# A change to a kernel

A Trainium2 kernel in raw Bass. Each change is traced through the code before it is run; then its result is given, and at the end why.

## The inputs

The reference program's inputs, by name, type and shape:

~~~text
x: float32 [1250, 512]
src: int32 [41250]
dst: int32 [41250]
edge_attr_4: float32 [41250, 4]
edge_attr_8: float32 [41250, 8]
L0_gnn_W_up0: float32 [128, 128]
L0_gnn_W_up1: float32 [128, 128]
L0_gnn_W_mlp1: float32 [8, 64]
L0_gnn_W_mlp2: float32 [64, 64]
L0_gnn_W_mlp3: float32 [64, 64]
L0_gnn_W_mlp4: float32 [64, 512]
L0_gnn_W_out0: float32 [256, 128]
L0_gnn_W_out1: float32 [256, 128]
L0_mix_Wq: float32 [512, 512]
L0_mix_bq: float32 [512]
L0_mix_Wk: float32 [512, 512]
L0_mix_bk: float32 [512]
L0_mix_Wv: float32 [512, 512]
L0_mix_bv: float32 [512]
L0_mix_Wl: float32 [512, 512]
L0_mix_bl: float32 [512]
L0_ffn_ln_g: float32 [512]
L0_ffn_ln_b: float32 [512]
L0_ffn_w_r: float32 [8, 512]
L0_ffn_b_r: float32 [8]
L0_ffn_W1: float32 [8, 512, 2048]
L0_ffn_b1: float32 [8, 2048]
L0_ffn_W2: float32 [8, 2048, 512]
L0_ffn_b2: float32 [8, 512]
L1_gnn_W1: float32 [512, 1024]
L1_gnn_b1: float32 [1024]
L1_gnn_W2: float32 [1024, 512]
L1_gnn_b2: float32 [512]
L1_mix_w_qkv: float32 [512, 1536]
L1_mix_w_out: float32 [512, 512]
L1_mix_b_out: float32 [512]
L1_mix_ln_scale: float32 [512]
L1_ffn_router_w: float32 [11, 512]
L1_ffn_W1: float32 [6, 512, 341]
L1_ffn_b1: float32 [6, 341]
L1_ffn_W2: float32 [6, 341, 512]
L1_ffn_b2: float32 [6, 512]
~~~

## The kernel

This version passes the check below. Parts that the changes do not touch are left out, as marked.

~~~python
import math
from contextlib import ExitStack
import concourse.bass as bass
from concourse import mybir
P = 128
F32 = mybir.dt.float32
BF16 = mybir.dt.bfloat16
F16 = mybir.dt.float16
F32R = mybir.dt.float32r
I32 = mybir.dt.int32
ALU = mybir.AluOpType
ACT = mybir.ActivationFunctionType
# ... lines 13 to 19 left out
        self.turn, self.used, self.at = 0, [0] * banks, {}
# ... lines 21 to 31 left out
def graph_block_kernel(nc, A, out):
    N, D = A["x"].shape
    E = A["src"].shape[0]
    NT = -(-N // P)
    NP = NT * P
    C = D // P
    MUL = A["L0_gnn_W_up0"].shape[0]
    HID = A["L0_gnn_W_mlp2"].shape[0]
    R = A["edge_attr_8"].shape[1]
    Y = A["edge_attr_4"].shape[1]
    J = 4
    U = J * P
    UNITS = -(-E // U)
    FULL = E // U
    RING = 2
    TURN_UNITS = 4
    TURNS = -(-UNITS // TURN_UNITS)
    EPAD = TURNS * TURN_UNITS * U
    XPAD = EPAD // J
    REC = 8
    REC_UNITS = TURNS * TURN_UNITS
    GRAIN, BLOCK, GROUP = 32, 28, 16
    NB = -(-N // BLOCK)
    assert NB % 2 == 1 and (NB - 1) * BLOCK + GRAIN <= NP
    HALVES = 4
    EU = HALVES * 2 * P
    EDGE_UNITS = -(-(E + GROUP) // EU)
    assert (E // GROUP + 1) * GROUP + EU <= EPAD
    GROUP_COLS = -(-(-(-E // GROUP)) // P)
# ... lines 61 to 63 left out
    QUANTITIES = 10
# ... lines 65 to 69 left out
    with ctx:
# ... lines 71 to 77 left out
        edge_in = dram("edge_in", (EPAD, R))
        edge_hidden = dram("edge_hidden", (J // 2, 2, HID, XPAD))
        edge_records = dram("edge_records", (EPAD, REC))
        msg_dram = dram("msg_dram", (NB * BLOCK, QUANTITIES * MUL))
        ident = sb("ident", [P, P])
# ... lines 83 to 87 left out
        zeros16 = sb("zeros16", [P, D], BF16)
# ... lines 89 to 139 left out
        msg_rows = big_b[:, 0:NT * QUANTITIES * MUL].rearrange("p (t d) -> p t d", d=QUANTITIES * MUL)
        msg_first = xn_T[:, :, :].rearrange("p c n -> p (c n)")[:, 2 * D:2 * D + MSG_FIRST * QUANTITIES * MUL]\
            .rearrange("p (t d) -> p t d", d=QUANTITIES * MUL)
        with ExitStack() as overlay:
            def sb_r(name, shape):
                return overlay.enter_context(nc.sbuf_tensor(name, shape, F32R))
            H3_OUT = RING * 2 * TURN_UNITS * P
# ... lines 147 to 173 left out
        w_up = sb("w_up", [P, 2, MUL])
        bq_col = sb("bq_col", [P, C])
        gw1_hi = [over(f"gw1_hi{a}", a * D, [P, C, P]) for a in range(2)]
        b_row = {n: sb(f"{n}_row", [P, D]) for n in ("bk", "bv", "bl")}
# ... lines 178 to 180 left out
        w_mlp4 = sb("w_mlp4", [P, 4 * MUL])
        w_out = sb("w_out", [P, 2, 2, MUL])
        dst_int = sb("dst_int", [P, UNITS, J], I32)
        src_int = sb("src_int", [P, UNITS, J], I32)
        PER_ROW = EPAD // P
        FULL_ROWS, REST = E // PER_ROW, E % PER_ROW
        assert PER_ROW == GROUP_COLS * GROUP and REST
        edge_y = spare_b[:, 0:PER_ROW * Y]
# ... lines 189 to 205 left out
        record_space = Space(spare_b[:, PER_ROW * Y:])
        src_low = record_space.take(PER_ROW).bitcast(I32)
        src_f = record_space.take(PER_ROW)
        w_mlp1 = record_space.take(2 * 2 * 2 * HID).rearrange("p (w q m) -> p w q m", w=2, q=2)
        records = big_a[:, NT * D + C * D:2 * NT * D][:, 0:PER_ROW * REC].rearrange("p (e k) -> p e k", k=REC)
# ... lines 211 to 215 left out
        ea_slot = [mlp_space.take(TURN_UNITS * J * R).rearrange("p (u k) -> p u k", u=TURN_UNITS) for a in range(RING)]
        ea_T = [mlp_space.take(P) for a in range(RING)]
        mlp_space2 = Space(big_b[:, RING * 4 * TURN_UNITS * P:3 * C * D])
        h_slot = [mlp_space2.take(2 * TURN_UNITS * P).rearrange("p (k x) -> p k x", k=2) for a in range(RING)]
        h3_slot = [wide[:, H3_OUT + q * P:H3_OUT + (q + 1) * P] for q in range(HALVES)]
        h3_out = [wide[:, a * 2 * TURN_UNITS * P:(a + 1) * 2 * TURN_UNITS * P].rearrange("p (q x) -> p q x", q=2) for a in range(RING)]
        edge_space = Space(big_b[:, 0:RING * 4 * TURN_UNITS * P])
# ... lines 223 to 226 left out
        hot = [edge_space2.take(2 * GRAIN).rearrange("p (j n) -> p j n", j=2) for q in range(HALVES)]
        hot_y = [edge_space2.take(2 * Y * GRAIN).rearrange("p (j y n) -> p j y n", j=2, y=Y) for q in range(HALVES)]
# ... lines 229 to 234 left out
        src_ids = first_space.take(PER_ROW).bitcast(I32)
# ... lines 236 to 241 left out
        halves = [slice(0, HID), slice(HID, 2 * HID)]
# ... lines 243 to 264 left out
        for n in range(ALONE, TURNS + 1):
# ... lines 266 to 288 left out
        loads = {}
# ... lines 290 to 292 left out
        for n in ("x", "x_rest", "w_up", "Wk", "Wv", "Wl", "Wq", "mix_b", "mlp", "w_out", "dst_groups",
                  "edge_tables", "edge_in", "messages", "messages_rest"):
            load_sem(n)
        consts_ready = sem("consts_ready")
        ident_zeroed = sem("ident_zeroed")
        padding_ready = sem("padding_ready")
# ... lines 299 to 349 left out
        ident16 = sb("ident16", [P, P], BF16)
# ... lines 351 to 357 left out
        expert_b2 = w_mlp4[0:EX, :]
# ... lines 359 to 393 left out
        hx_rows = msg_rows[:, :, 0:D]
# ... lines 395 to 569 left out
        second_loaded = [sem(f"second_loaded{g}") for g in range(NT // 2)]
        k_max_ready = sem("k_max_ready")
        k_scale_ready = sem("k_scale_ready")
        q_exp = sem("q_exp")
        q_ready = sem("q_ready")
        mean_ready = sem("mean_ready")
        last_scale_ready = sem("last_scale_ready")
        route_exp = sem("route_exp")
        route_weighted = sem("route_weighted")
        sw2_ready = sem("sw2_ready")
        shid_split = sem("shid_split")
        sw2_hi_ready = sem("sw2_hi_ready")
        sw2_split = sem("sw2_split")
        sw2_used = sem("sw2_used")
        def partitions(n, largest):
            if n == 0:
                yield ()
            for part in range(min(n, largest), 0, -1):
                for rest in partitions(n - part, part):
                    yield (part, *rest)
        block = ctx.enter_context(nc.Block())
        def bank(key):
            return psum[:, ring.at[key][0], :]
        def claim(pe, key):
            b, n = ring.at[key]
            if n:
                pe.wait_ge(bank_free[b], n)
            return psum[:, b, :], bank_full[b]
        def filled(eng, key):
            b, n = ring.at[key]
            eng.wait_ge(bank_full[b], n + 1)
            return psum[:, b, :], bank_free[b]
        def drained(eng, key):
            b, n = ring.at[key]
            eng.wait_ge(bank_free[b], n + 1)
        def block_units(eng, b):
            return eng.value_load(span[0:1, 1, bass.ds(b, 1)], min_val=1, max_val=EDGE_UNITS)
        def expert_bounds(eng, i):
            return [eng.value_load(first_tile_int[0:1, bass.ds(2 * i + k, 1)], min_val=min(k, 1), max_val=TILES - (k < 2))
                    for k in range(3)]
        def step_counter(eng, name):
            step = eng.alloc_register(name)
            eng.reg_mov(step, 0)
            return step
        def next_step(eng, step):
            eng.reg_add(step, step, 1)
            return eng.snap(step, min_val=1, max_val=NB * EDGE_UNITS)
        tile_cols = [slice(t * P, t * P + P) for t in range(NT)]
        comp = [slice(0, MUL)] + [slice(MUL + m, D, 3) for m in range(3)]
        PAD_ROW = D // 2 // R
        PADS = [pad for pad in ((E, (EPAD - E) // PAD_ROW, PAD_ROW), (EPAD - (EPAD - E) % PAD_ROW, 1, (EPAD - E) % PAD_ROW))
                if pad[1] * pad[2]]
        PAD_DMAS = len(PADS)
        assert (EPAD - E) // PAD_ROW <= P
# ... lines 624 to 629 stand in the diff
                    row = (u * J + j) * R
                    eng.dma_start(w_mlp1[row:row + R, u % 2, j // 2, HID * (j % 2):HID * (j % 2) + HID], A["L0_gnn_W_mlp1"])\
                        .then_inc(loads["mlp"], 16)
            half = halves[part]
            eng.dma_start(w_mlp2[half, half], A["L0_gnn_W_mlp2"]).then_inc(loads["mlp"], 16)
            eng.dma_start(w_mlp3[half, half], A["L0_gnn_W_mlp3"]).then_inc(loads["mlp"], 16)
        @block.sync
        def _(sp):
            sp.wait_ge(padding_ready, 1)
            mlp_loads(sp, 0)
            sp.wait_ge(padding_ready, 2)
            for name, t0, t1 in (("x", 0, NT // 2), ("x_rest", NT // 2, NT - 1)):
                sp.dma_start(x_rows[:, t0:t1, :], A["x"][t0 * P:t1 * P, :].rearrange("(t p) d -> p t d", p=P))\
                    .then_inc(loads[name], 16)
# ... lines 644 to 675 stand in the diff
            hidden_cols = edge_hidden.rearrange("q h c x -> (h c) q x")
            for n in range(TURNS):
                a = n % RING
# ... lines 679 to 684 stand in the diff
                    sp.dma_start(sender_table.rearrange("(t p) d -> p t d", p=P), sender_rows).then_inc(sender_stored, 16)
                if n == 13:
                    sp.wait_ge(sender_stored, 16)
                    sp.dma_start(w_rows["Wq"], A["L0_mix_Wq"].rearrange("(c p) d -> p c d", p=P)).then_inc(loads["Wq"], 16)
                if n == 17:
                    sp.wait_ge(records_ready, 1)
                    sp.dma_start(edge_records.rearrange("(p e) k -> p (e k)", p=P), records.rearrange("p e k -> p (e k)"))\
                        .then_inc(records_stored, 16)
                if n == 19:
                    sp.wait_ge(span_ready, 1)
                    sp.wait_ge(records_stored, 16)
                    first = sp.value_load(span[0:1, 0, 0:1], min_val=0, max_val=XPAD - P)
# ... lines 697 to 703 stand in the diff
                sp.wait_ge(weights_done, s * 4 + q + 1)
                sp.sem_inc(loop_entered, 1)
                sp.dma_start(h3_slot[q], edge_hidden[q % 2, :, :, x].rearrange("h c x -> (h c) x"))\
                    .then_inc(half_loaded[q], 16)
            def record_load(q, s, x):
                sp.wait_ge(gathered[q], s * 32)
                sp.sem_inc(loop_entered, 1)
                sp.wait_ge(hot_y_ready, s * 4 + q + 1)
                sp.wait_ge(hot_low_ready, s * 4 + q + 1)
                sp.wait_ge(step_ready, s * 4 + q + 1)
                sp.sem_inc(loop_entered, 1)
                sp.dma_start(record[q].rearrange("p j k -> p (j k)"),
                             record_rows[x, record_cols(q)]).then_inc(record_loaded[q], 16)
            for a in range(RING):
                sp.wait_ge(h3_stored[a], len(range(a, TURNS, RING)) * 16)
            step = step_counter(sp, "sp_step")
            at = sp.alloc_register("sp_at")
            with sp.Fori(0, NB) as b:
                first = sp.value_load(span[0:1, 0, bass.ds(b, 1)], min_val=0, max_val=XPAD - P)
                sp.reg_mov(at, first)
                with sp.Fori(0, block_units(sp, b)) as u:
                    s = next_step(sp, step)
                    for c in range(2):
                        x0 = sp.snap(at, min_val=0, max_val=XPAD - P)
                        for q in (2 * c, 2 * c + 1):
                            hidden_load(q, s, bass.ds(x0, P))
                            record_load(q, s, bass.ds(x0, P))
                        sp.reg_add(at, at, P)
            s = next_step(sp, step)
            for q in range(2):
                hidden_load(q, s, slice(0, P))
                record_load(q, s, slice(0, P))
            sp.wait_ge(padding_ready, 4)
            for t in range(NT):
                if t == MSG_FIRST:
                    sp.wait_ge(msg_flushed, NB + 2)
                last_block = min((t * P + P - 1) // BLOCK, NB - 1)
                for k in range(2):
                    sp.wait_ge(msg_stored[k], 64 * (1 + (last_block + 2 - k) // 2))
                sp.dma_start((msg_rows if t >= MSG_FIRST else msg_first)[0:rows(t), t, :], msg_dram[t * P:t * P + rows(t), :])\
                    .then_inc(loads["messages_rest" if t >= MSG_FIRST else "messages"], 16)
            sp.wait_ge(adj_turned, NB + 4)
            sp.dma_start(adj_dram, adj_T).then_inc(adj_stored, 16)
            def spread(dst, name, what):
                sp.dma_start(dst, A[name].rearrange("(a d) -> a d", a=1).to_broadcast([P, A[name].shape[0]]))\
                    .then_inc(loads[what], 16)
            filled(sp, ("routersT",))
            sp.dma_start(expert_b2[:, :], A["L0_ffn_b2"]).then_inc(loads["expert_b2"], 16)
            sp.wait_ge(padding_ready, 5)
            sp.dma_start(bias_rows[0:HC, :], A["L1_gnn_b1"].rearrange("(c f) -> c f", f=P)).then_inc(loads["biases"], 16)
            flat_b1 = A["L1_ffn_b1"].rearrange("e f -> (e f)")
            sp.dma_start(bias_rows[HC:HC + SC - 1, :], flat_b1[0:(SC - 1) * P].rearrange("(c f) -> c f", f=P))\
                .then_inc(loads["biases"], 16)
            sp.dma_start(bias_rows[HC + SC - 1:HC + SC, 0:hidden_rows(SC - 1)],
                         flat_b1[(SC - 1) * P:SE * SF].rearrange("(c f) -> c f", c=1)).then_inc(loads["biases"], 16)
            def expert_weights(a, e, part):
                if part in (1, "1 first", "1 last"):
                    src = A["L0_ffn_W1"][bass.ds(e, 1), :, :] if not isinstance(e, int) else A["L0_ffn_W1"][e:e + 1, :, :]
                    src = src.rearrange("e (c p) f -> p (e c) f", p=P)
                    if part != "1 last":
                        sp.dma_start(ew1[a][:, 0:C // 2, :], src[:, 0:C // 2, :]).then_inc(ew1_loaded[a], 16)
                    if part != "1 first":
                        sp.dma_start(ew1[a][:, C // 2:, :], src[:, C // 2:, :]).then_inc(ew1_loaded[a], 16)
                else:
                    src = A["L0_ffn_W2"][bass.ds(e, 1), :, :] if not isinstance(e, int) else A["L0_ffn_W2"][e:e + 1, :, :]
                    src = src.rearrange("e (c p) d -> p (e c) d", p=P)
                    if part != "hi":
                        sp.dma_start(ew2_lo[a], src[:, 0:HALF, :]).then_inc(ew2_loaded[a], 16)
                    if part != "lo":
                        sp.dma_start(ew2_hi[a], src[:, HALF:FC, :]).then_inc(ew2_loaded[a], 16)
            sp.wait_ge(adj_stored, 16)
            sp.wait_ge(consts_ready, 4 + NT - 1)
# ... lines 776 to 813 left out
            spread(b_row["bk"][:, :], "L1_mix_b_out", "b_out")
            spread(b_row["bv"][:, :], "L1_mix_ln_scale", "b_out")
# ... lines 816 to 830 left out
            r = hidden_rows(SC - 1)
            sp.dma_start(sw2[SC - 1][0:r, :], flat_w2[(SC - 1) * P:(SC - 1) * P + r, :]).then_inc(loads["sw2"], 16)
            filled(sp, ("lastT", NT - 1))
            sp.dma_start(grid(big_a, SHID_END, SW2_FIRST, D), full_chunks[:, 0:SW2_FIRST, :]).then_inc(loads["sw2"], 16)
            for t in range(NT):
                drained(sp, ("down", t))
                sp.dma_start(out[t * P:t * P + rows(t), :], x_rows[0:rows(t), t, :]).then_inc(out_stored, 16)
            sp.wait_ge(out_stored, 16 * NT)
        @block.gpsimd
        def _(pool):
            nc.gpsimd.memset(w_mlp1, 0.0)
            nc.gpsimd.memset(w_mlp2[:, :], 0.0)
            nc.gpsimd.memset(w_mlp3[:, :], 0.0).then_inc(padding_ready, 1)
            nc.gpsimd.memset(ident[:, :], 0.0).then_inc(ident_zeroed, 1)
            nc.gpsimd.memset(x_rows[:, NT - 1, :], 0.0).then_inc(padding_ready, 1)
            def edge_inputs(n):
                if n >= RING:
                    pool.wait_ge(ea_transposed, n + 1)
                rows_of = A["edge_attr_8"]
                if n == TURNS - 1:
                    pool.wait_ge(loads["edge_in"], 16 * (1 + PAD_DMAS))
                    rows_of = edge_in
                at = n * TURN_UNITS * U
                pool.dma_start(ea_slot[n % RING][:, :, :], rows_of[at:at + TURN_UNITS * U, :]
                               .rearrange("(u p j) r -> p u (j r)", p=P, j=J)).then_inc(ea_loaded[n % RING], 16)
            for n in range(RING):
                edge_inputs(n)
            pool.wait_ge(ident_zeroed, 1)
            nc.gpsimd.affine_select(out=ident[:, :], in_=ident[:, :], compare_op=ALU.not_equal, fill=1.0, base=0,
                                    pattern=[[-1, P]], channel_multiplier=1).then_inc(consts_ready, 1)
            nc.gpsimd.memset(zeros16[:, :], 0.0).then_inc(padding_ready, 1)
            nc.gpsimd.iota(iota_nodes[:, :], [[1, NP]], base=0, channel_multiplier=0,
                           allow_small_or_imprecise_dtypes=True)
            nc.gpsimd.iota(block_lo[:, :], [[P, NT]], base=0, channel_multiplier=0,
                           allow_small_or_imprecise_dtypes=True)
            nc.gpsimd.iota(block_base, [[BLOCK, NB]], base=0, channel_multiplier=0, allow_small_or_imprecise_dtypes=True)
            nc.gpsimd.iota(group_id, [[1, GROUP_COLS]], base=0, channel_multiplier=GROUP_COLS,
                           allow_small_or_imprecise_dtypes=True)
            nc.gpsimd.iota(node_steps, [[FAR, NT], [1, STEPS]], base=-1, channel_multiplier=0,
                           allow_small_or_imprecise_dtypes=True)
            nc.gpsimd.memset(dst_groups, 2 ** 20)
            nc.gpsimd.iota(unit_id[:, :], [[0, 1]], base=0, channel_multiplier=1,
                           allow_small_or_imprecise_dtypes=True)
            nc.gpsimd.memset(kv_T[:, :, :], 0.0)
            nc.gpsimd.memset(src_ids, 0)
            nc.gpsimd.memset(ones_col[:, :], 1.0)
            nc.gpsimd.memset(edge_y, 0.0).then_inc(consts_ready, 1)
            pool.wait_ge(consts_ready, 2)
            per_row = GROUP_COLS * GROUP
            pool.dma_start(dst_groups[0:E // per_row, :], A["dst"][0:E // per_row * per_row].rearrange("(p k) -> p k", k=per_row))\
                .then_inc(loads["dst_groups"], 16)
            rest = E % per_row
            if rest:
                pool.dma_start(dst_groups[E // per_row:E // per_row + 1, 0:rest], A["dst"][E - rest:E].rearrange("(p k) -> p k", p=1))\
                    .then_inc(loads["dst_groups"], 16)
            nc.gpsimd.iota(hidden_id[:, :], [[P, SC]], base=0, channel_multiplier=1, allow_small_or_imprecise_dtypes=True)
            nc.gpsimd.tensor_scalar(real_row[:, :], unit_id[:, :], float(rows(NT - 1)), None, ALU.is_lt)
            nc.gpsimd.tensor_copy(ident16[:, :], ident[:, :]).then_inc(consts_ready, 1)
            for n in range(RING, TURNS):
                edge_inputs(n)
                if n == 10:
                    pool.wait_ge(reach_ready, 1)
                    nc.gpsimd.partition_all_reduce(reach_all, reach, P, RMAX).then_inc(reach_max_ready, 1)
            pool.wait_ge(sender_stored, 16)
            pool.wait_ge(span_ready, 1)
            def gather(q, indices):
                for j in range(2):
                    nc.gpsimd.indirect_dma_start(
                        out=sent[q][:, j, :], out_offset=None, in_=sender_table,
                        in_offset=bass.IndirectOffsetOnAxis(ap=indices[j], axis=0),
                        bounds_check=NP - 1, oob_is_err=False).then_inc(gathered[q], 16)
            def record_senders(q):
                return [record[q][:, j, REC - 1:REC].bitcast(I32) for j in range(2)]
            pool.wait_ge(first_records_loaded, 32)
            for q in range(HALVES):
                gather(q, [src_ids[:, j:j + 1] for j in range(2)])
            pool.sem_inc(hot_y_ready, 8)
            for q in range(2):
                pool.wait_ge(gathered[q], 32)
# ... lines 910 to 916 stand in the diff
                with pool.Fori(0, block_units(pool, b)) as u:
                    s = next_step(pool, step)
                    for q in range(HALVES):
                        ahead = (q + 2) % HALVES
                        pool.wait_ge(hot_low_ready, s * 4 + q + 5)
                        pool.wait_ge(scatter_done, s * 4 + q + 1)
                        pool.sem_inc(loop_entered, 1)
                        nc.gpsimd.tensor_tensor(hot_y[q], hot[q].unsqueeze(2).to_broadcast([P, 2, Y, GRAIN]),
                                                record[q][:, :, 0:Y].unsqueeze(3).to_broadcast([P, 2, Y, GRAIN]), ALU.mult)\
                            .then_inc(hot_y_ready, 1)
                        pool.wait_ge(record_loaded[ahead], s * 16 + (q + 2) // HALVES * 16)
                        pool.wait_ge(products_done, s * 4 + q + 3)
                        pool.sem_inc(loop_entered, 1)
                        gather(ahead, record_senders(ahead))
            nc.gpsimd.memset(bias_rows, 0.0).then_inc(padding_ready, 1)
            nc.gpsimd.memset(part_weights, 0.0)
            nc.gpsimd.memset(before_me, 0.0).then_inc(ident_zeroed, 1)
            pool.wait_ge(ident_zeroed, 2)
            for i, parts in enumerate(partitions(SE, SE)):
                for j, part in enumerate(parts):
                    nc.gpsimd.memset(part_weights[:, j, i:i + 1], part / SE)
            nc.gpsimd.affine_select(out=before_me, in_=before_me, compare_op=ALU.is_ge, fill=1.0, base=0,
                                    pattern=[[-1, P]], channel_multiplier=1).then_inc(consts_ready, 1)
            pool.wait_ge(adj_turned, NB + 4)
            for a in range(1, NT):
                nc.gpsimd.tensor_tensor(adj_sum, adj_T[:, 0, :] if a == 1 else adj_sum, adj_T[:, a, :], ALU.add).then_inc(consts_ready, 1)
                pool.wait_ge(consts_ready, 4 + a)
            pool.wait_ge(slots_ready, 1)
            pool.wait_ge(ln_ready[2], NT)
            pool.wait_ge(tokens_zeroed, 16 * len(zero_tiles))
            for k, scattered in enumerate((first_rows_scattered, second_rows_scattered)):
                for t in range(NT):
                    r = rows(t)
                    nc.gpsimd.indirect_dma_start(
                        out=tokens_sorted, out_offset=bass.IndirectOffsetOnAxis(ap=slot_int[0:r, k, t:t + 1], axis=0),
                        in_=hx_rows[0:r, t, :], in_offset=None,
                        bounds_check=(TILES + 2) * P - 1, oob_is_err=False).then_inc(scattered, 16)
                pool.wait_ge(scattered, 16 * NT)
                if k == 0:
                    pool.dma_start(tile_rows, tokens_sorted[0:P, :]).then_inc(tile_loaded, 16)
            pool.wait_ge(tile_transposed, 1)
            pool.dma_start(tile_rows, tokens_sorted[P:2 * P, :]).then_inc(tile_loaded, 16)
            pool.wait_ge(tokens_zeroed, 16 * len(zero_tiles))
            count = pool.value_load(first_tile_int[0:1, EX:EX + 1], min_val=EX, max_val=TILES)
            last = pool.value_load(first_tile_int[0:1, EX - 1:EX], min_val=EX - 1, max_val=TILES - 1)
            def tiles(start, end):
                with pool.Fori(start, end) as t:
                    pool.wait_ge(tile_transposed, t + 2)
                    pool.sem_inc(loop_entered, 1)
                    pool.dma_start(tile_rows, tokens_sorted[bass.ds(t * P + 2 * P, P), :]).then_inc(tile_loaded, 16)
                    pool.wait_ge(tile_out_ready, t + 2)
                    pool.sem_inc(loop_entered, 1)
                    pool.dma_start(mixed_sorted[bass.ds(t * P, P), :], tile_out).then_inc(tile_stored, 16)
# ... lines 970 to 983 left out
        def _(act):
# ... lines 985 to 987 left out
            act.wait_ge(padding_ready, 1)
            mlp_loads(act, 1)
            def front(steps):
                for key, k, n in [piece for step in steps for piece in step]:
# ... lines 992 to 1007 left out
                    if key[0] == "kvT":
                        act.wait_ge(consts_ready, 2)
# ... lines 1010 to 1014 left out
            def silu(layer, n):
                if not 0 <= n < TURNS:
# ... lines 1017 to 1023 left out
                scale = R ** -0.5 if layer == 0 else SILU_2MOM * HID ** -0.5
                nc.scalar.activation(dst, layer_banks(n), ACT.Silu, scale=scale).then_inc(silu_done[layer], 1)
            for n in range(TURNS + 1):
# ... lines 1027 to 1035 left out
            def spread(dst, name, what):
                act.dma_start(dst, A[name].rearrange("(a d) -> a d", a=1).to_broadcast([P, A[name].shape[0]]))\
                    .then_inc(loads[what], 16)
            def router_loads():
# ... lines 1040 to 1049 left out
                spread(b_row["bl"][:, :], "L1_gnn_b2", "router_bias")
            act.wait_ge(span_ready, 1)
            act.wait_ge(layer_done[0], TURNS)
# ... lines 1053 to 1063 left out
            def block_steps_of(b, k):
                act.wait_ge(block_steps_ready, b + 1)
                act.sem_inc(loop_entered, 1)
                with act.Fori(0, act.snap(units, min_val=1, max_val=EDGE_UNITS)) as u:
                    s = next_step(act, step)
                    for q in range(HALVES):
                        act.wait_ge(record_loaded[q], s * 16)
                        act.wait_ge(scatter_done, s * 4 + q + 1)
                        for j in range(2):
                            last = nc.scalar.activation(hot_step[q][:, j, :, :], block_steps[k], ACT.Sign, bias=record[q][:, j, Y + 1:Y + 2])
# ... lines 1074 to 1082 left out
            def block_store(b, k):
# ... lines 1084 to 1086 left out
                for g, n in enumerate((3, 2, 2, 3)):
                    act.dma_start(msg_dram[bass.ds(b * BLOCK, BLOCK), at * MUL:(at + n) * MUL],
                                  msg_stage[k][g * GRAIN:g * GRAIN + BLOCK, 0:n * MUL]).then_inc(msg_stored[k], 16)
# ... lines 1090 to 1120 left out
            alpha = SILU_2MOM * HID ** -0.5 * (2 * MUL) ** -0.5 / AVG_NUM_NEIGHBORS
# ... lines 1122 to 1337 left out
        def _(dve):
# ... lines 1339 to 1362 left out
            def by_group(x):
                return x.unsqueeze(1).to_broadcast([P, NB, GROUP_COLS])
            def by_block(x):
                return x.unsqueeze(2).to_broadcast([P, NB, GROUP_COLS])
            def spans(part):
                if part == 0:
                    dve.wait_ge(loads["dst_groups"], 16 * (1 + (E % (GROUP_COLS * GROUP) > 0)))
                    dve.wait_ge(consts_ready, 2)
# ... lines 1371 to 1385 left out
                if part == 3:
                    dve.wait_ge(reach_max_ready, 1)
                    settle(nc.vector.tensor_scalar(span_f[:, 0, :], reach_all[0:1, 0:NB], -1.0, float(SPAN_GROUPS), ALU.mult, ALU.add))
                    settle(nc.vector.tensor_scalar(span_f[:, 0, :], span_f[:, 0, :], float(-(-E // GROUP) - 1), None, ALU.min))
# ... lines 1390 to 1396 left out
                    settle(nc.vector.tensor_scalar(span[:, 1, :], span_len, int(math.log2(per_unit)), None, ALU.logical_shift_right))
# ... lines 1398 to 1408 left out
            def records_built(part):
                if part == 0:
                    dve.wait_ge(loads["edge_tables"], 16 * TABLE_DMAS)
                    settle(nc.vector.tensor_scalar(src_low, src_ids, P - 1, None, ALU.bitwise_and))
                    nc.vector.tensor_copy(src_f, src_ids)
                    dve.wait_ge(sender_stored, 16)
                    settle(nc.vector.tensor_copy(records[:, :, Y + 2], src_low))
                if part == 1:
                    nc.vector.tensor_copy(records[:, :, 0:Y], edge_y.rearrange("p (e y) -> p e y", y=Y))
                    nc.vector.tensor_copy(records[:, :, Y], dst_groupf)
                    settle(nc.vector.tensor_copy(records[:, :, REC - 1].bitcast(I32), src_ids))
                if part == 2:
                    settle(nc.vector.tensor_tensor(src_f, records[:, :, Y + 2], src_f, ALU.subtract))
                    settle(nc.vector.tensor_scalar(src_f, src_f, float(FAR // P), 0.5, ALU.mult, ALU.add))
                    nc.vector.tensor_tensor(records[:, :, Y + 1], src_f, records[:, :, Y], ALU.subtract).then_inc(records_ready, 1)
            def front(steps):
                for key, k, n in [piece for step in steps for piece in step]:
# ... lines 1426 to 1431 left out
                    if key == ("gram_k", 0):
                        dve.wait_ge(loads["mix_b"], 64)
                    if key[0] == "gram_k":
                        drained(dve, ("col_sum",))
                        nc.vector.scalar_tensor_tensor(gram_k[:, key[1], :], b_row["bk"][:, :], col_sum[:, key[1]:key[1] + 1], full,
                                                       ALU.mult, ALU.add).then_inc(free, 1)
                    if key[0] == "u":
                        nc.vector.scalar_tensor_tensor(u_row, b_row["bk"][0:1, :], float(N), full[0:1, :], ALU.mult, ALU.add)\
                            .then_inc(free, 1)
                    if key[0] == "mix_bias":
                        nc.vector.tensor_tensor(mix_bias[:, :], full, b_row["bl"][:, :], ALU.add).then_inc(free, 1)
# ... lines 1443 to 1451 left out
            for n in range(TURNS + 1):
                if n + 1 < TURNS:
# ... lines 1454 to 1480 left out
            def block_work(b):
                with dve.Fori(0, block_units(dve, b)) as u:
                    s = next_step(dve, step)
                    for q in range(HALVES):
# ... lines 1485 to 1487 left out
                        nodes = iota_nodes[:, bass.ds(b * BLOCK, GRAIN)]
                        nc.vector.tensor_tensor(hot[q], nodes.unsqueeze(1).to_broadcast([P, 2, GRAIN]),
                                                record[q][:, :, Y:Y + 1].to_broadcast([P, 2, GRAIN]), ALU.is_equal)
                        for j in range(2):
                            last = nc.vector.tensor_scalar(hot_low[q][:, j, :], iota_nodes[:, 0:P], record[q][:, j, Y + 2:Y + 3],
# ... lines 1493 to 1497 left out
                        s0 = sent[q][:, :, 0:MUL].unsqueeze(2).to_broadcast([P, 2, 2, MUL])
                        s1 = sent[q][:, :, MUL:].rearrange("p j (m u) -> p j m u", u=MUL)
                        nc.vector.tensor_tensor(prod[q][:, :, 0:2, :], w[:, :, 0:2, :], s0, ALU.mult)
                        nc.vector.tensor_tensor(prod[q][:, :, 5:8, :], s1, w[:, :, 2:3, :].to_broadcast([P, 2, 3, MUL]), ALU.mult)
                        nc.vector.tensor_tensor(prod[q][:, :, 2:5, :], s1, w[:, :, 3:4, :].to_broadcast([P, 2, 3, MUL]), ALU.mult)\
# ... lines 1503 to 1515 left out
            nc.vector.tensor_tensor(own, own, ident[:, :].unsqueeze(1).to_broadcast([P, NT - 1, P]), ALU.add)
            nc.vector.tensor_tensor(adj_T[:, NT - 1, (NT - 1) * P:], adj_T[:, NT - 1, (NT - 1) * P:], ident[:, :], ALU.add)\
# ... lines 1518 to 1521 left out
            nc.vector.tensor_tensor(routers_scaled[:, :, :], routers_T[:, :, 0:EX], ln_g.to_broadcast([P, C, EX]), ALU.mult)\
                .then_inc(routers_ready, 1)
            roots = [1]
            def moments(row, t, twice=False):
                settle(nc.vector.bn_stats(stats[:, t, :], row))
# ... lines 1527 to 1553 left out
            def count_members(t0, t1):
                settle(nc.vector.tensor_copy(choice_f[:, :, t0:t1], top_idx[:, t0:t1, 0:TOP].rearrange("p t k -> p k t")))
                ids = iota_nodes[:, 0:EX].unsqueeze(1).to_broadcast([P, t1 - t0, EX])
                for k in range(TOP):
                    last = nc.vector.tensor_tensor(chosen[:, k, t0:t1, :], ids,
                                                   choice_f[:, k, t0:t1].unsqueeze(2).to_broadcast([P, t1 - t0, EX]), ALU.is_equal)
# ... lines 1560 to 1598 left out
            settle(nc.vector.tensor_tensor(tile_tests[:, :, :], counts.unsqueeze(2).to_broadcast([P, EX, NT]),
                                           block_lo[:, :].unsqueeze(1).to_broadcast([P, EX, NT]), ALU.is_gt))
# ... lines 1601 to 1606 left out
            nc.vector.tensor_tensor(place[:, :, :], full[:, 0:NT * EX].rearrange("p (t e) -> p t e", e=EX),
                                    place_base[:, :].unsqueeze(1).to_broadcast([P, NT, EX]), ALU.add).then_inc(free, 1)
# ... lines 1609 to 1625 left out
            for k in range(TOP):
                settle(nc.vector.tensor_tensor(chosen[:, k, :, :], chosen[:, k, :, :],
                                               gate[:, k, :].unsqueeze(2).to_broadcast([P, NT, EX]), ALU.mult))
# ... lines 1629 to 1730 left out
            for t in range(NT):
                full, free = filled(dve, ("agg2", t))
                nc.vector.scalar_tensor_tensor(conv_out[:, t % 2, :], full, dinv[:, t:t + 1], b_row["bl"][:, :], ALU.mult, ALU.add)\
# ... lines 1734 to 1757 left out
            def queries(t):
                full, free = filled(dve, ("q", t))
                settle(nc.vector.tensor_reduce(q_max[:, :], heads(full), AX_X, ALU.max))
                nc.vector.tensor_tensor(heads(q_rows[:, t, :]), heads(full), q_max[:, :].unsqueeze(2).to_broadcast([P, HEADS, HD]),
                                        ALU.subtract).then_inc(free, 1)
                drained(dve, ("q", t))
            def normalised_queries(t):
# ... lines 1765 to 1767 left out
                nc.vector.tensor_tensor(heads(q_rows[:, t, :]), heads(q_rows[:, t, :]),
                                        q_sum[:, t % 2, :].unsqueeze(2).to_broadcast([P, HEADS, HD]), ALU.mult).then_inc(q_ready, 1)
# ... lines 1770 to 1795 left out
            for t in range(NT + 2):
                if t < NT:
                    full, free = filled(dve, ("att", t))
                    nc.vector.tensor_tensor(att_rows[:, t, :], full, b_row["bk"][:, :], ALU.add).then_inc(free, 1)
                    drained(dve, ("att", t))
                    numbers[t] = moments(att_rows[:, t, :], t)
                if 1 <= t <= NT:
                    u = t - 1
                    inverse_roots(u, numbers[u])
                    settle(nc.vector.scalar_tensor_tensor(att_rows[:, u, :], att_rows[:, u, :], meanvar[:, u, 0:1], b_row["bv"][:, :],
# ... lines 1806 to 1818 left out
            def routing():
# ... lines 1820 to 1838 left out
                settle(nc.vector.tensor_tensor(part_prod[:, :, :], part_weights[:, :, :],
                                               route_coef[:, 0, :].unsqueeze(1).to_broadcast([1, SE, PARTS]), ALU.mult))
# ... lines 1841 to 1843 left out
            def hidden_weights():
# ... lines 1845 to 1852 left out
                settle(nc.vector.tensor_tensor(past[:, 0:SE, :], past[:, 0:SE, :],
                                               expert_w_all[:, :].unsqueeze(2).to_broadcast([P, SE, SC]), ALU.mult))
# ... lines 1855 to 1889 left out
        def _(pe):
            pe.wait_ge(consts_ready, 1)
            pe.sem_inc(ea_transposed, RING)
            def weight_turned(w, c):
# ... lines 1894 to 1896 left out
                for o in range(C):
                    last = nc.tensor.transpose(out_b[:, o * P:o * P + P], w_rows[w][:, o, c * P:c * P + P], ident[:, :])
                return last
            def rows_turned(t):
                pe.wait_ge(ln_ready[0], t + 1)
                out_b, full = claim(pe, ("xT", t))
                for c in range(C):
                    last = nc.tensor.transpose(out_b[:, c * P:c * P + P], ln_rows[:, t, comp[c]], ident[:, :])
                return last
            def sender_piece(t):
                pe.wait_ge(loads["w_up"], 32)
                drained(pe, ("xT", t))
                out_b, full = claim(pe, ("sender", t))
                for c in range(C):
                    last = nc.tensor.matmul(out_b[:, c * P:c * P + P], xn_T[:, c, tile_cols[t]], w_up[:, min(c, 1), :],
# ... lines 1912 to 1924 left out
            def gram_turned(j):
                out_b, full = claim(pe, ("gramT", j))
                for i in range(j):
                    drained(pe, ("gram", i))
                    last = nc.tensor.transpose(out_b[:, i * P:(i + 1) * P], gram[:, i, j * P:(j + 1) * P], ident[:, :])
# ... lines 1930 to 1953 left out
            def kv_piece(k, n):
                if k == 0:
                    claim(pe, ("kvT",))
                    drained(pe, ("u",))
                    pe.wait_ge(loads["mix_b"], 64)
                    for i in range(C):
                        drained(pe, ("gram_k", i))
                for c in range(k * C // n, (k + 1) * C // n):
# ... lines 1962 to 1964 left out
                    last = nc.tensor.matmul(bank(("kvT",))[:, cols], b_row["bv"][0:1, cols], u_row[:, cols], start=False, stop=True)
# ... lines 1966 to 1976 left out
            def bias_piece(k, n):
                pe.wait_ge(loads["mix_b"], 64)
                return by_chunk(("mix_bias",), k, n, lambda out_b, c, at: nc.tensor.matmul(
                    out_b, bq_col[:, c:c + 1].to_broadcast([P, P]), m2[:, c, :], **at))
# ... lines 1981 to 2016 left out
            pe.wait_ge(loads["mlp"], 16 * (TURN_UNITS * J + 4))
            def edge_inputs(n):
                if n >= TURNS:
# ... lines 2020 to 2023 left out
                for u in range(TURN_UNITS):
                    last = nc.tensor.matmul(ea_bank(n)[u * J * R:(u + 1) * J * R, :], ea_slot[n % RING][:, u, :], ident[:, :],
                                            start=True, stop=True)
                last.then_inc(ea_transposed, 1)
            def layer_1(n):
                if not 0 <= n < TURNS:
# ... lines 2030 to 2033 left out
                for w in range(2):
                    for q in range(2):
                        for k in range(2):
                            part = slice(k * 2 * J * R, (k + 1) * 2 * J * R)
# ... lines 2038 to 2040 left out
            def layer_2(n):
                if not 0 <= n < TURNS:
# ... lines 2043 to 2050 left out
            def layer_3(n):
                if not 0 <= n < TURNS:
# ... lines 2053 to 2060 left out
            for n in range(TURNS + 1):
# ... lines 2062 to 2072 left out
            pe.wait_ge(silu_done[2], TURNS)
            pe.wait_ge(loads["w_out"], 64)
            def tile_weights(q):
                for j in range(2):
                    last = nc.tensor.matmul(tile_w[q % 2][:, j, :], h3_slot[q][halves[j], :], w_mlp4[halves[j], :], start=True, stop=True)
                last.then_inc(weights_done, 1)
            pe.sem_inc(scatter_done, 8)
            pe.wait_ge(padding_ready, 3)
# ... lines 2081 to 2084 left out
            bands = [slice(g * GRAIN, (g + 1) * GRAIN) for g in range(4)]
            step = step_counter(pe, "pe_step")
            def block_work(b, k):
# ... lines 2088 to 2090 left out
                nc.tensor.matmul(msg_psum[k], zeros16[:, 0:P], zeros16[:, 0:3 * MUL], start=True, stop=False, skip_group_check=True)
                nc.tensor.matmul(adj_psum[k], zeros16[:, 0:P], zeros16[:, 0:NT * STEPS], start=True, stop=False, skip_group_check=True)
# ... lines 2093 to 2120 left out
            def transposes(key, pieces):
                out_b, full = claim(pe, key)
                at = 0
                for piece in pieces:
                    r, n = piece.shape
                    last = nc.tensor.transpose(out_b[0:n, at:at + r], piece, ident[0:r, 0:r])
                    at += r
                last.then_inc(full, 1)
            def messages_of(t):
                return (msg_rows if t >= MSG_FIRST else msg_first)[:, t, :]
            def chunks(row):
                return [row[:, c * P:c * P + P] for c in range(row.shape[1] // P)]
            pe.wait_ge(msg_flushed, NB + 2)
            pe.wait_ge(adj_flushed, NB + 2)
            pe.wait_ge(consts_ready, 3)
            pe.wait_ge(loads["routers"], 80)
            for key in chain_order():
# ... lines 2138 to 2146 left out
                elif key[0] == "msgT1":
                    out_b, full = claim(pe, key)
                    parts = chunks(messages_of(key[1]))
                    for m, i in enumerate((0, 3, 5)):
                        nc.tensor.transpose(out_b[:, m * P:m * P + P], parts[i], ident[:, :])
                    for m, i in enumerate((1, 4, 6)):
                        last = nc.tensor.matmul(out_b[:, D - P:], parts[i], ident[:, :], start=(m == 0), stop=(m == 2))
                    last.then_inc(full, 1)
                elif key[0] == "degree":
                    pe.wait_ge(consts_ready, 4 + NT - 1)
# ... lines 2157 to 2163 left out
                elif key[0] == "router_bias":
                    pe.wait_ge(routers_ready, 1)
                    out_b, full = claim(pe, key)
                    for c in range(C):
                        last = nc.tensor.matmul(out_b[:, 0:EX], routers_T[:, c, EX + PARTS + 1:EX + PARTS + 2].to_broadcast([P, P]),
# ... lines 2169 to 2177 left out
                else:
# ... lines 2179 to 2184 left out
                    for c, (i0, i1) in enumerate(((0, 7), (4, 1), (5, 2), (6, 3))):
                        w = w_out[:, min(c, 1), :, :]
# ... lines 2187 to 2190 left out
            pe.wait_ge(consts_ready, 4)
            out_b, full = claim(pe, ("rank",))
            nc.tensor.matmul(out_b[:, 0:(NT + 1) * EX], ones_col[:, :].to_broadcast([P, P]),
# ... lines 2194 to 2208 left out
            def tile_transposes():
                for c in range(C):
                    last = nc.tensor.transpose(tile_psum(c), tile_rows[:, c * P:c * P + P], ident[:, :])
# ... lines 2212 to 2333 left out
            for t in range(NT):
                out_b, full = claim(pe, ("ek", t))
                r = rows(t)
                for c in range(C):
                    last = nc.tensor.transpose(out_b[0:r, c * P:c * P + P], ek_T[:, c, t * P:t * P + r], ident[:, :])
# ... lines 2339 to 2381 left out
            for key in ffn_order():
# ... lines 2383 to 2414 left out
                elif key == ("expert_w",):
                    nc.tensor.matmul(out_b[:, 0:SE], ones_col[0:1, :].to_broadcast([1, P]), expert_w[:, 0, :], start=True, stop=True)
                    last = nc.tensor.matmul(out_b[0:SE, SE:SE + 1], expert_w[:, 0, :], ones_col[0:1, :], start=True, stop=True)
                elif key == ("b2_mix",):
                    last = nc.tensor.matmul(out_b, expert_w_col[:, :].to_broadcast([SE, P]), expert_b2[0:SE, :], start=True, stop=True)
# ... lines 2420 to 2435 left out
~~~

## The check

Each version is built for the chip and then run in the instruction-level simulator with its race detector on. The run must end, and the outputs must be finite and agree with the reference within bounds. A version can fail by a data race, a semaphore race, a deadlock, NaN or inf, wrong values, a read of memory that it has not written, or a refusal by the build. The simulator fills memory that was never written with NaN and refuses most reads of bytes that still belong to an earlier tile.

## Change 1, to the kernel above

~~~diff
--- before.py
+++ after.py
@@ -624,6 +624,7 @@
         zero_tiles = [tokens_sorted[t * P:(t + 1) * P, :] for t in range(TILES + 2)]
         zero_tiles += [mixed_sorted[t * P:(t + 1) * P, :] for t in range(-(-TOP * N // P), TILES)]
         TABLE_DMAS = 4
+        LATE = 5
         def mlp_loads(eng, part):
             for u in range(2 * part, 2 * part + 2):
                 for j in range(J):
@@ -644,32 +645,39 @@
             sp.dma_start(x_rows[0:rows(NT - 1), NT - 1, :], A["x"][(NT - 1) * P:N, :]).then_inc(loads["x_rest"], 16)
             for w in ("Wk", "Wv", "Wl"):
                 sp.dma_start(w_rows[w], A[f"L0_mix_{w}"].rearrange("(c p) d -> p c d", p=P)).then_inc(loads[w], 16)
-            sp.dma_start(w_up[:, 0, :], A["L0_gnn_W_up0"]).then_inc(loads["w_up"], 16)
-            sp.dma_start(w_up[:, 1, :], A["L0_gnn_W_up1"]).then_inc(loads["w_up"], 16)
-            for b in ("bk", "bv", "bl"):
-                sp.dma_start(b_row[b][:, :], A[f"L0_mix_{b}"].rearrange("(a d) -> a d", a=1).to_broadcast([P, D]))\
-                    .then_inc(loads["mix_b"], 16)
-            sp.dma_start(bq_col[:, :], A["L0_mix_bq"].rearrange("(c p) -> p c", p=P), allow_slow_non_contiguous=True).then_inc(loads["mix_b"], 16)
-            split = math.gcd(E, 11 * 15 * 2)
-            last_turn = (TURNS - 1) * TURN_UNITS * U
-            sp.dma_start(edge_in[last_turn:E, :].rearrange("(a b) r -> a (b r)", a=2),
-                         A["edge_attr_8"][last_turn:E, :].rearrange("(a b) r -> a (b r)", a=2)).then_inc(loads["edge_in"], 16)
-            sp.wait_ge(padding_ready, 3)
-            zero_rows = zeros16[:, :].bitcast(F32)
-            for e0, n, row in PADS:
-                sp.dma_start(edge_in[e0:e0 + n * row, :].rearrange("(a b) r -> a (b r)", b=row), zero_rows[0:n, 0:row * R])\
-                    .then_inc(loads["edge_in"], 16)
-            for j in range(2):
-                sp.dma_start(w_mlp4[HID * j:HID * j + HID, :], A["L0_gnn_W_mlp4"]).then_inc(loads["w_out"], 16)
-            for k in range(2):
-                sp.dma_start(w_out[:, k, :, :], A[f"L0_gnn_W_out{k}"].rearrange("(c p) v -> p c v", p=P))\
-                    .then_inc(loads["w_out"], 16)
-            sp.wait_ge(consts_ready, 2)
-            for tab, a, w in ((src_ids, A["src"], 1), (edge_y, A["edge_attr_4"].rearrange("e y -> (e y)"), Y)):
-                k = PER_ROW * w
-                sp.dma_start(tab[0:FULL_ROWS, :], a[0:FULL_ROWS * k].rearrange("(p k) -> p k", k=k)).then_inc(loads["edge_tables"], 16)
-                sp.dma_start(tab[FULL_ROWS:FULL_ROWS + 1, 0:REST * w], a[FULL_ROWS * k:E * w].rearrange("(p k) -> p k", p=1))\
-                    .then_inc(loads["edge_tables"], 16)
+            def late_loads(n):
+                if n == 0:
+                    for k in range(2):
+                        sp.dma_start(w_up[:, k, :], A[f"L0_gnn_W_up{k}"]).then_inc(loads["w_up"], 16)
+                if n == 1:
+                    for b in ("bk", "bv", "bl"):
+                        sp.dma_start(b_row[b][:, :], A[f"L0_mix_{b}"].rearrange("(a d) -> a d", a=1).to_broadcast([P, D]))\
+                            .then_inc(loads["mix_b"], 16)
+                    sp.dma_start(bq_col[:, :], A["L0_mix_bq"].rearrange("(c p) -> p c", p=P), allow_slow_non_contiguous=True)\
+                        .then_inc(loads["mix_b"], 16)
+                if n == 2:
+                    last_turn = (TURNS - 1) * TURN_UNITS * U
+                    sp.dma_start(edge_in[last_turn:E, :].rearrange("(a b) r -> a (b r)", a=2),
+                                 A["edge_attr_8"][last_turn:E, :].rearrange("(a b) r -> a (b r)", a=2)).then_inc(loads["edge_in"], 16)
+                    sp.wait_ge(padding_ready, 3)
+                    zero_rows = zeros16[:, :].bitcast(F32)
+                    for e0, n, row in PADS:
+                        sp.dma_start(edge_in[e0:e0 + n * row, :].rearrange("(a b) r -> a (b r)", b=row), zero_rows[0:n, 0:row * R])\
+                            .then_inc(loads["edge_in"], 16)
+                if n == 3:
+                    for j in range(2):
+                        sp.dma_start(w_mlp4[HID * j:HID * j + HID, :], A["L0_gnn_W_mlp4"]).then_inc(loads["w_out"], 16)
+                    for k in range(2):
+                        sp.dma_start(w_out[:, k, :, :], A[f"L0_gnn_W_out{k}"].rearrange("(c p) v -> p c v", p=P))\
+                            .then_inc(loads["w_out"], 16)
+                if n == 4:
+                    sp.wait_ge(consts_ready, 2)
+                    for tab, a, w in ((src_ids, A["src"], 1), (edge_y, A["edge_attr_4"].rearrange("e y -> (e y)"), Y)):
+                        k = PER_ROW * w
+                        sp.dma_start(tab[0:FULL_ROWS, :], a[0:FULL_ROWS * k].rearrange("(p k) -> p k", k=k))\
+                            .then_inc(loads["edge_tables"], 16)
+                        sp.dma_start(tab[FULL_ROWS:FULL_ROWS + 1, 0:REST * w], a[FULL_ROWS * k:E * w].rearrange("(p k) -> p k", p=1))\
+                            .then_inc(loads["edge_tables"], 16)
             record_rows = edge_records.rearrange("(x j) k -> x (j k)", j=J)
             def record_cols(q):
                 return slice(q % 2 * 2 * REC, (q % 2 + 1) * 2 * REC)
@@ -679,6 +687,7 @@
                 sp.wait_ge(silu_done[2], n + 1)
                 sp.dma_start(hidden_cols[:, :, n * TURN_UNITS * P:(n + 1) * TURN_UNITS * P], h3_out[a])\
                     .then_inc(h3_stored[a], 16)
+                late_loads(n)
                 if n == 11:
                     for t in range(NT):
                         drained(sp, ("sender", t))
@@ -697,7 +706,7 @@
                     for q in range(2):
                         sp.dma_start(first_record[q].rearrange("p j k -> p (j k)"),
                                      record_rows[bass.ds(first, P), record_cols(q)]).then_inc(first_records_loaded, 16)
-                for tile in zero_tiles[n::TURNS]:
+                for tile in zero_tiles[n - LATE::TURNS - LATE] if n >= LATE else []:
                     sp.dma_start(tile.rearrange("p (h d) -> p h d", h=2), zeros16[:, :].bitcast(F32).unsqueeze(1).to_broadcast([P, 2, D // 2]))\
                         .then_inc(tokens_zeroed, 16)
             def hidden_load(q, s, x):
@@ -910,7 +919,9 @@
                 gather(q, [first_record[q][:, j, REC - 1:REC].bitcast(I32) for j in range(2)])
             pool.wait_ge(records_ready, 1)
             pool.wait_ge(layer_done[0], TURNS)
-            nc.gpsimd.memset(msg_rows[P - GRAIN:P, NT - 1, :], 0.0).then_inc(padding_ready, 1)
+            no_rows = zeros16[P - GRAIN:P, :].bitcast(F32).unsqueeze(1).to_broadcast([GRAIN, 2 * D // (D // 2) + 1, D // 2])
+            nc.gpsimd.tensor_tensor(msg_rows[P - GRAIN:P, NT - 1, :].rearrange("p (a d) -> p a d", d=D // 2), no_rows, no_rows, ALU.add)\
+                .then_inc(padding_ready, 1)
             pool.wait_ge(padding_ready, 4)
             step = step_counter(pool, "pool_step")
             with pool.Fori(0, NB) as b:
~~~

### Trace

**Step 1, the hunks.**
1. `LATE = 5`, a Python constant.
2. The loads of `w_up`, `mix_b`, `edge_in`, `w_out` and `edge_tables`, with the waits on `padding_ready` 3 and `consts_ready` 2, move into `late_loads(n)` for n = 0 to 4. The assignment `split` goes.
3. `late_loads(n)` is called in the sync turn loop, after the wait `silu_done[2] >= n + 1` and the store of `h3_out[a]`.
4. `zero_tiles[n::TURNS]` becomes `zero_tiles[n - LATE::TURNS - LATE]` from n = 5.
5. On gpsimd the memset of `msg_rows[P - GRAIN:P, NT - 1, :]` becomes a `tensor_tensor` add of two views of `zeros16`; the increment of `padding_ready` stays.

**Step 2, are the semaphore totals kept?** `w_up`: two DMAs, 32, and PE waits for 32. `mix_b`: three rows and one column, 64, against waits for 64. `edge_in`: 16·(1 + PAD_DMAS), as the pool waits. `w_out`: two plus two, 64. `edge_tables`: two tables times two DMAs, 64 = 16·TABLE_DMAS. Each waiter asks for the full total, so partial completions of a DMA cannot meet it early.

**Step 3, names.** `split` is not used in any printed sync line. `math` is still used elsewhere. `last_turn` and `zero_rows` are local to `late_loads` and read only in its n == 2 branch. `PADS`, `PAD_DMAS`, `FULL_ROWS` and `REST` are defined outside. `sp` is the block function's argument, which the nested function closes over.

**Step 4, the waits that moved.** `padding_ready >= 3` covered every sync read of `zeros16`. Those reads are the PADS DMAs (same branch, after the wait) and the zero tiles. The first zero tile is now issued at n = 5, after n = 2 has passed the wait on the same sequencer. The first three `padding_ready` increments are the `w_mlp3` memset, the `x_rows` memset and the `zeros16` memset. The fourth comes much later from the same in-order engine, so 3 means that `zeros16` is written.
`consts_ready >= 2` guards the loads that overwrite the zeroed `src_ids` and `edge_y`. The pool increments at `affine_select` (1) and at `edge_y` (2), the latter after the `src_ids` memset. The wait stands right before the loads at n = 4.

**Step 5, is every tile zeroed once?** With M = TURNS − LATE, n = 5 takes start 0, n = 6 start 1, and n = TURNS − 1 start M − 1, all with stride M. Those are all the residues, so each tile is sent once and `tokens_zeroed` reaches 16·len(zero_tiles). M is positive, because the loop has branches up to n == 19 on which later waits depend. The scatter waits for the full count.

**Step 6, can the later loads close a cycle?** Turn n's loads require `silu_done[2] >= n + 1`, hence PE's `layer_3(n)` and the activation of turn n.
- `edge_in`, issued at n = 2: the waiter is the pool's `edge_inputs(TURNS - 1)`. Silu of turn 2 needs slots 0, 1 and 2, and the pool issues those first. No cycle.
- `w_out`, n = 3: the printed PE wait is after `silu_done[2] >= TURNS`. No cycle.
- `edge_tables`, n = 4: `records_built(0)` waits for them and then, in the same part, for `sender_stored`. That is issued by sync at n == 11, so the vector engine could not pass that part before turn 11 in the old version either. The earlier wait asks for something issued at turn 4. If that part held back silu of turn 4, the old code would hang on `sender_stored` too.
- `consts_ready` 2 and `padding_ready` 3: the pool passes them before `edge_inputs(2)`, and `ea_transposed` of later turns does not gate them.

**Step 7, `w_up` at n = 0.** `sender_piece` has PE wait for `loads["w_up"]` 32. If PE reached it before issuing `layer_3(0)`, sync would wait for `silu_done[2] >= 1` while PE waits for the load: a deadlock. PE's turn loop and the schedule of the front steps (after `range(ALONE, TURNS + 1)`) are left out. The printed evidence: the senders are required drained only at n == 11, and each needs its `xT` bank drained. The old queue placed `w_up` after x, `x_rest` and three D × D weights, which suits a use some turns in. This does not prove the order, so the place stays open.

**Step 8, `mix_b` at n = 1.** The waits are in `gram_k`, `kv_piece` and `bias_piece`. The name `gram_k` and its `col_sum` operand put it after the gram over all NT tiles, and `kv_piece` needs `gram_k` and `u` drained. A use before silu of turn 1 would need that whole chain finished in the first turns or in the part before them. That is less likely than a `w_up` problem, though the schedule is again unseen.

**Step 9, shapes of the new add.** `comp[c]` slices feed 128-row transposes, so MUL = 128 and D = 512. A `msg_rows` row is 10·128 = 1280 elements. Rearranged by d = 256 it is [32, 5, 256]. The input is `zeros16[96:128, :]`, 512 bf16 viewed as 256 fp32; the count is 1024 // 256 + 1 = 5, which gives [32, 5, 256]. The shapes match.
All operands are in SBUF and start at partition 96. GpSimd can run a `tensor_tensor`, and the code already gives it broadcast inputs for `hot_y`. A step of 0 appears only on reads. The sum 0 + 0 is 0.

**Step 10, is the new read of `zeros16` ordered?** The writer is the pool's own memset. Program order alone is not relied on in this code, as the `ident_zeroed` wait shows. The pool passes `pool.wait_ge(consts_ready, 2)` after that memset, and the second increment is on the later `edge_y` memset. By then the `zeros16` share of every core is done; each core also reads only its own 16 partitions. `unit_id` is read under the same cover. Sync DMAs and PE also read `zeros16`, and reads against reads do not conflict. No later writer is printed.

**Step 11, is the write ordered as before?** The destination bytes are the same, behind `records_ready`, `layer_done[0] >= TURNS` and the gathers. `padding_ready` goes to 4 on completion of the add, and the pool and sync (`sp.wait_ge(padding_ready, 4)`) wait for it before the message loads. The ordering holds.

**Step 12, the late destinations.** `w_up`, `bq_col`, `b_row` and `w_mlp4` are their own tensors; `w_out` is too. `edge_y` and `src_ids` are held zeroed until the load, and their printed readers are behind `edge_tables`, directly or through `records_ready`. The next use of `w_mlp4` as `expert_b2` is far behind `routersT`. `w_rows["Wq"]` still loads at 13.

**Step 13, weighing.** No printed line yields a fault. The riskiest point is the `w_up` load behind `silu_done[2] >= 1`, where an early sender piece would deadlock; the printed evidence leans against it. The riskiest new access, the pool read of `zeros16`, is closed by `pool.wait_ge(consts_ready, 2)`. The forecast is a pass, with deadlock as the alternative.

Verdict before the run: it passes the check (chance of passing: 77 in 100).

### Result

The version failed with a data race.

~~~text
RaceCondition: Serialization hazard (Pool instruction with Q7 core 6 reading SBUF partitions 96-111 then Pool instruction with Q7 core 0 reading SBUF partitions 96-111): the earlier instruction completes at semaphore $170 >= 64 and engine Pool has only waited for $170 >= 32 when the current instruction issues; two Q7 cores both reading, or both writing, the same 16 SBUF partitions at the same time can corrupt data and hang the Pool engine (seen on trn2 hardware). Make the Pool engine wait for the earlier instruction's completion before it issues the current one.
Earlier instruction:
I-699 :  PL DMACopy out=[dt.float32@big_b_set+512:[[12800, 128], [1, 512]]] in=[dt.float32@sender_table_set:[[512, 1280], [1, 512]], dt.int32@big_a_set+12643:[[12800, 128], [1, 1]], R[Pool_val_1279_697]] queue=qPoolDynamic mode=Copy oob_is_err=False cce_op=AluOpType.bypass single_packet=False ant_dge_precooked=False  update:S[gathered0]+=16
Current instruction:
I-709 :  PL TensorTensor wait:S[layer_done0]>=21 out=[dt.float32@big_b_set+1240320:[[12800, 32], [1, 1280]]] in=[dt.float32@zeros16_set+24576:[[256, 32], [0, 5], [1, 256]], dt.float32@zeros16_set+24576:[[256, 32], [0, 5], [1, 256]]] op=AluOpType.add  update:S[padding_ready]++1
~~~

## Trying a fix

The earlier instruction, I-699, is the second `first_record` gather of `q == 0`. The two `src_ids` gathers bring `gathered[0]` to 32 and the next pair to 64, but Pool has waited only for 32. Its Q7 core 6 may still be reading indices in partitions 96-111. The current I-709 is the new `tensor_tensor`, whose operands start at partition 96, so core 0 reads 96-111. The replaced memset read nothing. Step 10's claim that each core reads only its own 16 partitions is false here. The repair must cover every unfinished Pool reader: `gathered[0]` and `gathered[1]` at 64, `gathered[2]` and `gathered[3]` at 32; it also waits for the `ident16` copy through `consts_ready` 3, and the all-reduce through `reach_max_ready`. Waits before the add keep its footprint; widening it would overwrite other partitions.

~~~diff
--- before.py
+++ after.py
@@ -920,4 +920,8 @@
             pool.wait_ge(records_ready, 1)
             pool.wait_ge(layer_done[0], TURNS)
+            pool.wait_ge(consts_ready, 3)
+            pool.wait_ge(reach_max_ready, 1)
+            for q in range(HALVES):
+                pool.wait_ge(gathered[q], 64 if q < 2 else 32)
             no_rows = zeros16[P - GRAIN:P, :].bitcast(F32).unsqueeze(1).to_broadcast([GRAIN, 2 * D // (D // 2) + 1, D // 2])
             nc.gpsimd.tensor_tensor(msg_rows[P - GRAIN:P, NT - 1, :].rearrange("p (a d) -> p a d", d=D // 2), no_rows, no_rows, ALU.add)\
~~~

All index gathers, the `ident16` copy and the all-reduce finish before the add issues, and the existing wait for `padding_ready` 4 covers the add before the loop. Every count comes from Pool instructions issued earlier, and later increments follow the waits, so neither a deadlock nor a semaphore race should arise. What remains is a second fault hidden by the first, above all the unseen turn schedule behind the moved `w_up` load, or a left-out Pool reader. Neither looks likely. Chance of passing: 85 in 100.

The patched version passed the check.

The run bears out the waits together. None was tested alone, and the patched version was not run on a chip. The message names only the gather that brings `gathered[0]` to 64; the other `gathered` waits follow from the same rule, and no run shows that they are needed. It cures the fault by order: the index reads finish before the add issues. The `reach_max_ready` wait is likely redundant, a guess at the left-out raise of `span_ready`, since `spans` waits for it first. Given up is overlap of the last gathers with the add. The `gathered` waits could also stand right after the gather loop.

## Why change 1 failed

The rule, stated by the message, is that two Q7 cores must not both read, or both write, the same 16 partitions at once. Cores count from the operand's start partition, so an add that starts at `P - GRAIN` shifts the map. Before the change the memset had no input, so no read pair existed. `records_ready` and `layer_done[0]` come from other engines and say nothing about a gather. A chip could be harmed: data corrupted, the engine hung.

The trace in hindsight. Step 10 visited the faulty instruction and closed it wrongly. It applied the start-0 map to an operand that starts elsewhere, and it said "reads against reads do not conflict" of the sync DMAs and PE only; between Q7 cores on the same partitions that does not hold, and the step did not ask. It looked for writers of `zeros16` and not for earlier Pool reads still in flight. Step 11 called the write "behind" the gathers, without counting which of them had been awaited. Step 13 repeated the error when it called the pool read of `zeros16` closed by `pool.wait_ge(consts_ready, 2)`: that wait comes before the gathers and cannot order them. Its sentence "No printed line yields a fault" is false too: the gathers, the waits for only 32 and the add's start partition are all printed.

Step 6 speaks of "slots 0, 1 and 2", but `RING` is 2; it meant the inputs of three turns. The deadlock left open in steps 7 and 8 did not occur: the patched version keeps the loads in `late_loads` and passes in the simulator.

To carry over. When a Pool write without inputs becomes a compute instruction with SBUF inputs at a nonzero start partition, count the Q7 cores from that start and check that a wait or an explicit drain covers every earlier Pool instruction, with the full count for a gather's index reads, even where both only read.
